# A change to a kernel

A Trainium2 kernel in raw Bass. Each change is traced through the code before it is run; then its result is given, and at the end why.

## The inputs

From the reference program:

~~~python
kernel_name = 'mk_xattn_ffn_d4_seqx_r4_1aedd6'
~~~

The reference program's inputs, by name, type and shape:

~~~text
x: float32 [4, 512, 256]
ctx_512: float32 [4, 512, 128]
L0_xattn_Wk: float32 [256, 256]
L0_xattn_bk: float32 [256]
L0_xattn_Wq: float32 [256, 256]
L0_xattn_bq: float32 [256]
L0_xattn_Wv: float32 [256, 256]
L0_xattn_bv: float32 [256]
L0_xattn_Wck: float32 [128, 256]
L0_xattn_bck: float32 [256]
L0_xattn_Wcq: float32 [256, 256]
L0_xattn_bcq: float32 [256]
L0_xattn_Wcv: float32 [128, 256]
L0_xattn_bcv: float32 [256]
L0_xattn_Wp: float32 [256, 256]
L0_xattn_bp: float32 [256]
L0_ffn_W1: float32 [1024, 256]
L0_ffn_b1: float32 [1024]
L0_ffn_W2: float32 [256, 1024]
L0_ffn_b2: float32 [256]
L1_xattn_Wq: float32 [256, 256]
L1_xattn_bq: float32 [256]
L1_xattn_Wk: float32 [128, 256]
L1_xattn_bk: float32 [256]
L1_xattn_Wv: float32 [128, 256]
L1_xattn_bv: float32 [256]
L1_xattn_Wo: float32 [256, 256]
L1_xattn_bo: float32 [256]
L1_ffn_W1: float32 [1024, 256]
L1_ffn_b1: float32 [1024]
L1_ffn_W2: float32 [256, 1024]
L1_ffn_b2: float32 [256]
L1_ffn_scale: float32 []
L2_xattn_ln1_g: float32 [256]
L2_xattn_ln1_b: float32 [256]
L2_xattn_ln2_g: float32 [256]
L2_xattn_ln2_b: float32 [256]
L2_xattn_a1_wq: float32 [16, 256, 32]
L2_xattn_a1_wk: float32 [16, 256, 32]
L2_xattn_a1_wv: float32 [16, 256, 32]
L2_xattn_a1_li1_w: float32 [512, 256]
L2_xattn_a1_li1_b: float32 [256]
L2_xattn_a1_lnx_g: float32 [256]
L2_xattn_a1_lnx_b: float32 [256]
L2_xattn_a1_lny_g: float32 [256]
L2_xattn_a1_lny_b: float32 [256]
L2_xattn_a1_ln3_g: float32 [256]
L2_xattn_a1_ln3_b: float32 [256]
L2_xattn_a1_li2_w: float32 [256, 1024]
L2_xattn_a1_li2_b: float32 [1024]
L2_xattn_a1_li3_w: float32 [1024, 256]
L2_xattn_a1_li3_b: float32 [256]
L2_xattn_a2_wq: float32 [16, 256, 32]
L2_xattn_a2_wk: float32 [16, 128, 32]
L2_xattn_a2_wv: float32 [16, 128, 32]
L2_xattn_a2_li1_w: float32 [512, 256]
L2_xattn_a2_li1_b: float32 [256]
L2_xattn_a2_lnx_g: float32 [256]
L2_xattn_a2_lnx_b: float32 [256]
L2_xattn_a2_lny_g: float32 [128]
L2_xattn_a2_lny_b: float32 [128]
L2_xattn_a2_ln3_g: float32 [256]
L2_xattn_a2_ln3_b: float32 [256]
L2_xattn_a2_li2_w: float32 [256, 1024]
L2_xattn_a2_li2_b: float32 [1024]
L2_xattn_a2_li3_w: float32 [1024, 256]
L2_xattn_a2_li3_b: float32 [256]
L2_ffn_w1_w: float32 [1024, 256]
L2_ffn_w1_s: float32 [1024]
L2_ffn_w2_w: float32 [1024, 256]
L2_ffn_w2_s: float32 [1024]
L2_ffn_h1_w: float32 [1024, 1024]
L2_ffn_h1_s: float32 [1024]
L2_ffn_h2_w: float32 [1024, 1024]
L2_ffn_h2_s: float32 [1024]
L2_ffn_w3_w: float32 [256, 1024]
L2_ffn_w3_s: float32 [256]
L3_xattn_Wq: float32 [256, 256]
L3_xattn_Wkv: float32 [512, 128]
L3_xattn_Wo: float32 [256, 256]
L3_ffn_gate_w: float32 [1024, 256]
L3_ffn_up_w: float32 [1024, 256]
L3_ffn_down_w: float32 [256, 1024]
L3_ffn_s_in: float32 [1]
L3_ffn_s_in_down: float32 [1]
~~~

## The kernel

This version passes the check below. Parts that the changes do not touch are left out, as marked.

~~~python
from collections import namedtuple
from contextlib import ExitStack
import numpy as np
import concourse.bass as bass
from concourse import mybir
P = 128
B, S, C, CC = 4, 512, 256, 128
HEADS = 16
NT = B * S // P
TB = S // P
KC = C // P
FF = 4 * C
KF = FF // P
# ... lines 14 to 26 left out
        self.sem, self.step, self.value = ctx.enter_context(nc.semaphore(name)), step, 0
    def due(self):
        self.value += self.step
        return Event(self, self.value)
# ... lines 31 to 34 left out
    def wait_ge(self, *events):
        for event in events:
            if event is not None and self.seen.get(event.by, 0) < event.value:
                self.seen[event.by] = event.value
                self.engine.wait_ge(event.by.sem, event.value)
class Banks:
    def __init__(self, aps):
        self.aps, self.free, self.n = aps, [None] * len(aps), 0
    def take(self):
        i = self.n % len(self.aps)
        self.n += 1
        return i, self.aps[i]
# ... lines 47 to 49 left out
Stats = namedtuple("Stats", "tiles t0 t1 ready var root done")
# ... lines 51 to 53 left out
Turn = namedtuple("Turn", "tiles ident bank after mm evac dst dst_low affine temp evac_after mid done")
# ... lines 55 to 67 left out
RowsOut = namedtuple("RowsOut", "at un bank dst after copied spill landing spill_read")
# ... lines 69 to 74 left out
UnitIn = namedtuple("UnitIn", "at un back raw_dram rec_dram after landing")
Divide = namedtuple("Divide", "at un back ot first after done")
ProjectOut = namedtuple("ProjectOut", "ot n t bank after mm weight")
Residual = namedtuple("Residual", "bank dst src after done")
# ... lines 79 to 85 stand in the diff
PickEven = namedtuple("PickEven", "pick lora pair bank after mm dst copy_after done")
Adapt = namedtuple("Adapt", "s w1 w2 w1e w2e even odd odd_cols scale term after w1_done w2_pool w2_vector")
PickInit = namedtuple("PickInit", "pick done")
SplitBlock = namedtuple("SplitBlock", "raw row high low after row_after copied free done")
# ... lines 90 to 96 stand in the diff
Turn16 = namedtuple("Turn16", "pieces qo bank after mm dst copy_after done")
GateUp = namedtuple("GateUp", "at x gate up bank_g bank_u after_g after_u mm_g mm_u hid alpha_g alpha_u hid_after silu done")
Down = namedtuple("Down", "bank hq Dt after mm alpha t done")
Store = namedtuple("Store", "dst src after landing")
# ... lines 101 to 106 left out
def build_program(nc, dram, out):
    ctx = ExitStack()
    with ctx:
        def sb(scope, name, shape, dt=F32):
            return scope.enter_context(nc.sbuf_tensor(name, shape, dt))
        signals = {}
        def due(name):
            if name not in signals:
                signals[name] = Signal(nc, ctx, name)
            return signals[name].due()
        def sem(event):
            return event.by.sem
# ... lines 119 to 128 left out
        add = plan.append
# ... lines 130 to 132 left out
        def load(dst, src, after=()):
# ... lines 134 to 138 left out
        bank_t = [ctx.enter_context(nc.psum_tensor(f"bank_t{i}", [P, 2, 512], F32)) for i in range(3)]
        bank_o = ctx.enter_context(nc.psum_tensor("bank_o", [P, 512], F32))
        bank_m = ctx.enter_context(nc.psum_tensor("bank_m", [P, 512], F32))
        ALL = Banks([bank_t[i][:, c, :] for i in range(3) for c in range(2)] + [bank_o[:, :], bank_m[:, :]])
        X = sb(ctx, "X", [P, NT, C])
        XT = sb(ctx, "XT", [P, B, KC, S])
        ctxT = sb(ctx, "ctxT", [P, B, S])
        xn = sb(ctx, "xn", [P, 2, TB, C])
# ... lines 147 to 150 left out
        ident = sb(ctx, "ident", [P, P])
# ... lines 152 to 158 left out
        x_in = [load(X[:, TB * b:TB * b + TB, :], dram["x"][b].rearrange("(t p) c -> p t c", p=P)) for b in range(B)]
# ... lines 160 to 173 left out
        def add_rows(dst, row, after, op=ALU.add):
# ... lines 175 to 177 left out
        xn_free = [None, None]
        bias_added = [None] * B
        never = lambda t: None
        def turn(tiles, after, evac, dst, dst_low=None, affine=None, temp=None, evac_after=(), ring=None):
            ring = ALL if ring is None else ring
            i_bank, bank = ring.take()
# ... lines 184 to 192 left out
            add(Turn(tiles, ident, bank, [*after, const_ready, free], mm, evac, dst, dst_low, affine, temp,
# ... lines 194 to 196 left out
        def copy_to(dst):
            def evac(b, k, tiles, after, more=()):
                return turn(tiles, after, "vector" if k % 2 else "scalar", dst(b, k), evac_after=more)
            return evac
        def norm_transposed(tile_of, ready, evac, width=C, gate=None, batches=range(B)):
# ... lines 202 to 204 left out
            for b in batches:
                if b == b0 + 1:
                    e_stats = norm_stats(tile_of, ready, TB * b, TB * b1 + TB)
                e_n = normalise([(xn[:, b % 2, i, 0:width], tile_of(TB * b + i), TB * b + i) for i in range(TB)],
                                [e_first if b == b0 else e_stats, xn_free[b % 2]])
                mine = []
                for k in range(width // P):
                    e_t, e_e = evac(b, k, [xn[:, b % 2, i, k * P:(k + 1) * P] for i in range(TB)], [e_n],
                                    [gate(b, e_n)] if gate else [])
                    mine.append(e_e)
                xn_free[b % 2] = e_t
                events.append(mine)
# ... lines 217 to 259 left out
        def attention(tag, scope, D, jobs, project, st, norm=None):
# ... lines 261 to 296 left out
            tiles = Banks([bank_t[i] for i in range(3)])
# ... lines 298 to 335 left out
            def project_stack(un, which):
# ... lines 337 to 340 left out
                mm, e_f, e_h, e_l = due("stack_projected"), due("stack_full"), due("stack_high"), due("stack_low")
# ... lines 342 to 405 left out
            def turn_max_rows(un, e):
                i_bank, bank = misc.take()
                mm, copied = due("rows_turned"), due("rows_copied")
# ... lines 409 to 503 left out
            def feed(upto, most=2):
                fed = []
                for _ in range(most):
                    if n_max[0] < min(upto, len(flat)):
                        un = flat[n_max[0]][0]
                        if len(un.stacked) == un.n_parts:
                            fed.append(smax(*flat[n_max[0]]))
# ... lines 511 to 523 left out
            if norm is not None:
                chores.append(norm.rest)
# ... lines 526 to 529 left out
            while n_max[0] < unit_ticks:
# ... lines 531 to 535 left out
            for un in units:
# ... lines 537 to 541 left out
                for g in range(n_groups):
                    for place, kt in enumerate(key_tiles(un.job["mode"])):
                        parts = []
                        for p in range(at.GP):
                            fed = feed(at_tick + lead + 1)
                            parts.append(probabilities(un, g * at.GP + p, kt, fed))
                            if len(pending) > lag:
                                pending.pop(0)()
# ... lines 550 to 553 left out
                        pending.append(lambda un=un, g=g, kt=kt, place=place, parts=parts: values(
# ... lines 555 to 557 left out
            while pending:
                pending.pop(0)()
            run_all()
        def project_into(dst, Wo, src=None):
            src = dst if src is None else src
            def project(b, OT, n, ready, ring, OT_free, later):
                def step(t):
                    i_bank, bank = ring.take()
                    mm, done = due("out_projected"), due("residual_added")
                    at = slice(TB * b + t, TB * b + t + 2)
                    add(ProjectOut(OT, n, t, bank, [ring.free[i_bank], *ready], mm, Wo))
                    out = Residual(bank, dst[:, at, :], src[:, at, :], [mm, bias_added[b]], done)
# ... lines 570 to 575 left out
        def load_context():
            ctx_tok = xn[:, :, :, :].rearrange("p s t c -> p (s t c)").rearrange("p (t c) -> p t c", c=CC)
            e_in = load(ctx_tok, dram["ctx_512"].rearrange("b (t p) c -> p (b t) c", p=P), xn_free)
            for b in range(B):
                e_t, e_c = turn([ctx_tok[:, TB * b + i, :] for i in range(TB)], [e_in], "scalar", ctxT[:, b, :])
            xn_free[:] = [e_t, e_t]
# ... lines 582 to 588 left out
        def L0_xattn(scope):
# ... lines 590 to 608 left out
            attention("L0", scope, 16, [
                dict(qsrc=xsrc, ksrc=xsrc, Wq=W["Wq"], Wk=W["Wk"], Wv=W["Wv"], bq=bq[:, 0, :], bk=bq[:, 1, :],
                     bv=rows["bv"], mode="causal"),
                dict(qsrc=xsrc, ksrc=csrc, Wq=W["Wcq"], Wk=Wc["Wck"], Wv=Wc["Wcv"], bq=bq[:, 2, :],
                     bk=bq[:, 3, :], bv=rows["bcv"], mode="full")], project_into(X, Wo), st, norm)
        def norm_x(src=None, evac=None, ready=never, **more):
            src = X if src is None else src
# ... lines 616 to 618 left out
        ALL_TERMS = (("high", "high"), ("high", "low"), ("low", "high"))
        def three_passes(stationary, moving, ks, parts=ALL_TERMS):
            return [(stationary(a, k), moving(b, k)) for k in range(ks) for a, b in parts]
        def split_ffn(scope, tag, src, dst, bias, W1, b1, W2, make_w, affine=None, exact=False):
            e_w = []
            xs = [{w: sb(scope, f"{tag}_x{i}_{w}", [P, KC, S], F32R) for w in ("high", "low")} for i in range(2)]
# ... lines 625 to 631 stand in the diff
                n_t[0] += 1
                return i, t32[i][:, :]
            def norm(b):
                e = norm_stats(lambda t: src[:, t, :], never, TB * b, TB * b + TB)
                e_n = normalise([(xn[:, b % 2, i, :], src[:, TB * b + i, :], TB * b + i) for i in range(TB)],
                                [e, xn_free[b % 2]])
                bias_added[b] = add_rows(dst[:, TB * b:TB * b + TB, :], bias, [e_n])
                return e_n
            def turned(b, e_n):
                events = []
                for k in range(KC):
                    tiles = [xn[:, b % 2, i, k * P:(k + 1) * P] for i in range(TB)]
                    high, low = (xs[b % 2][w][:, k, :] for w in ("high", "low"))
                    if affine is None:
                        xn_free[b % 2], e = turn(tiles, [e_n], "split", high, low, evac_after=[x_free[b % 2]])
                    else:
                        i, t = temporary()
                        g, b_ = affine
                        xn_free[b % 2], e = turn(tiles, [e_n], "affine_split", high, low,
                                                 (g[:, k:k + 1], b_[:, k:k + 1]), t, [x_free[b % 2], t_free[i]])
# ... lines 652 to 660 stand in the diff
                    i, t = temporary()
                    mm, gelu = due("hidden_summed"), due("gelu_done")
                    copier = ("scalar", "vector")[m % 2]
                    if copier == "scalar":
                        due("gelu_done")
                    split = due("hidden_split")
                    add(Hidden3(bank, terms, [ALL.free[i_bank], e_w[0], *e_x], mm, t, [mm, t_free[i]], b1[:, m:m + 1],
                                gelu, copier, h["high"][:, m, :], h["low"][:, m, :], [h_free[b % 2]], split))
                    ALL.free[i_bank] = gelu
# ... lines 670 to 704 stand in the diff
            T1, T2 = sb(scope, "L0f_T1", [P, KC, FF], F32R), sb(scope, "L0f_T2", [P, KF, C], F32R)
            scratch = sb(scope, "L0f_scratch", [P, 2, KC * FF])
            th = sb(scope, "L0f_th", [P, 2, 4])
            loads = [weight_load(W1[:, :, :], "L0_ffn_W1_T", KC), weight_load(W2[:, :, :], "L0_ffn_W2_T", KF),
# ... lines 709 to 711 left out
            def ternary(i, W, T, loaded):
                i_bank, bank = ALL.take()
# ... lines 714 to 719 left out
            split_ffn(scope, "L0f", X, X, b2, {"high": T1}, b1, {"high": T2},
                      [lambda: ternary(0, W1, T1, loads[0]), lambda: ternary(1, W2, T2, loads[1])], exact=True)
        def L1_xattn(scope):
# ... lines 723 to 735 left out
            attention("L1", scope, 16, [dict(
                qsrc=lambda b: (XT[:, b, :, :], KC, xt[b]), ksrc=lambda b: (ctxT[:, b:b + 1, :], 1, []),
                Wq=Wq, Wk=Wk, Wv=Wv, bq=bq[:, 0, :], bk=bq[:, 1, :], bv=bv, mode="full")], project_into(X, Wo), st, norm)
        def L1_ffn(scope):
            W1, W2 = sb(scope, "L1f_W1", [P, KC, FF]), sb(scope, "L1f_W2", [P, KF, C])
            b1, b2 = sb(scope, "L1f_b1", [P, KF]), sb(scope, "L1f_b2", [P, C])
            scale = sb(scope, "L1f_scale", [P, 1])
            W1e = [sb(scope, f"L1f_W1e{i}", [P, KC, FF]) for i in range(2)]
            W2e = [sb(scope, f"L1f_W2e{i}", [P, KF, C]) for i in range(2)]
# ... lines 745 to 749 left out
            hT = [sb(scope, f"L1f_hT{i}", [P, KF, S]) for i in range(2)]
            loads = [weight_load(W1[:, :, :], "L1_ffn_W1_T", KC), weight_load(W2[:, :, :], "L1_ffn_W2_T", KF),
# ... lines 752 to 756 left out
            def gate(b, e_n):
                if b not in keep:
                    keep[b] = due("lora_kept")
                    add(Keep(lora[:, b, :], xn[0:32, b % 2, 0, :], [e_n], keep[b]))
# ... lines 761 to 764 left out
            for b in range(B):
                bias_added[b] = add_rows(X[:, TB * b:TB * b + TB, :], b2, [normal_done])
            def prepare(b):
                s = b % 2
                for pair in range(4):
                    i_bank, bank = ALL.take()
                    mm, done = due("even_picked"), due("even_out")
                    add(PickEven(pick, lora[:, b, :], pair, bank, [e_pick, keep[b], ALL.free[i_bank]], mm,
                                 even[s][:, 2 * pair:2 * pair + 2, :].rearrange("p j c -> p (j c)"),
# ... lines 774 to 777 left out
                s_ = Adapt(s, W1, W2, W1e[s], W2e[s], even[s], odd[s], odd_cols, scale, term,
# ... lines 779 to 784 left out
            for b in range(B):
                if b + 1 < B:
                    weights.append(prepare(b + 1))
                w1, w2, e_w1, e_w2 = weights[b]
                for m in range(KF):
                    i_bank, bank = ALL.take()
                    mm, e_h = due("hidden_summed"), due("gelu_done")
                    add(Hidden(bank, w1, XT[:, b, :, :], KC, m, [ALL.free[i_bank], *xt[b], e_w1], mm, ACT.Gelu,
                               hT[b % 2][:, m, :], b1[:, m:m + 1], [mm, h_free[b % 2]], e_h))
                    ALL.free[i_bank] = e_h
                for t in range(TB):
                    i_bank, bank = ALL.take()
                    mm, done = due("output_summed"), due("output_added")
                    add(Output(bank[:, 0:C], hT[b % 2], w2, t, TB * b + t, [ALL.free[i_bank], e_h, *e_w2], mm, X,
                               [mm, bias_added[b]], done))
# ... lines 800 to 806 left out
        def L2_entry_norms(Y, a):
# ... lines 808 to 811 left out
            if a == "a1":
                e = norm_stats(lambda t: X[:, t, :], never)
                e = normalise([(Y[:, t, :], X[:, t, :], t) for t in range(NT)], [e])
            ready = []
            for b in range(B):
# ... lines 817 to 820 left out
                ready.append(add_rows(v, b_, [e_m]))
            return ready
        def L2_attention(scope, a, Y):
# ... lines 824 to 863 left out
            bias_added[:] = [None] * B
# ... lines 865 to 867 left out
        def L2_feed_forward(scope, a, Y, dst):
            t = f"L2f{a}"
            W1, W2 = sb(scope, f"{t}_W1", [P, KC, FF]), sb(scope, f"{t}_W2", [P, KF, C])
            b1, b2 = sb(scope, f"{t}_b1", [P, KF]), sb(scope, f"{t}_b2", [P, C])
            aff, loads = load_affine(scope, t, [f"{a}_ln3_g", f"{a}_ln3_b"])
            loads += [weight_load(W1[:, :, :], f"L2_xattn_{a}_li2_w", KC), weight_load(W2[:, :, :], f"L2_xattn_{a}_li3_w", KF),
# ... lines 874 to 878 left out
            W1s, W2s = ({w: sb(scope, f"{t}_W{i}_{w}", list(W.shape), F32R) for w in ("high", "low")}
                        for i, W in ((1, W1), (2, W2)))
# ... lines 881 to 886 left out
            split_ffn(scope, t, Z, dst, b2, W1s, b1, W2s, [lambda: split_weight(W1s, W1, loads[2]),
                                                           lambda: split_weight(W2s, W2, loads[3])],
                      affine=(aff[:, 0, :], aff[:, 1, :]))
        def L2_xattn():
            with ExitStack() as outer:
# ... lines 892 to 895 left out
                stage(lambda scope: L2_feed_forward(scope, "a2", Y, X))
        def L2_ffn(scope):
            parts = ("high", "low")
            act = [{w: sb(scope, f"L2g_act{i}_{w}", [P, 2, KF, S], F32R) for w in parts} for i in range(2)]
            xs = {w: act[1][w][:, :, 0:KC, :] for w in parts}
            raw = [sb(scope, f"L2g_raw{i}", [P, KF, P]) for i in range(2)]
            wsplit = [{w: sb(scope, f"L2g_w{i}_{w}", [P, KF, P], F32R) for w in parts} for i in range(2)]
            h32, s3 = [ctxT[:, i, :] for i in range(2)], ctxT[:, 2, 0:C]
            sc = sb(scope, "L2g_scales", [P, 4, KF])
            e_small = [load(sc[:, i, :], dram[f"L2_ffn_{n}_s_cols"]) for i, n in enumerate(("w1", "w2", "h1", "h2"))]
            e_small.append(row_load(s3, "L2_ffn_w3_s"))
            one = ([(n, m, KC) for m in range(KF) for n in ("w1", "w2")]
                   + [(n, m, KF) for n in ("h1", "h2") for m in range(KF)] + [("w3", m, KC) for m in range(KF)])
# ... lines 909 to 932 left out
            def passes(terms, after):
                s = Passes(terms, after, due("block_summed"))
                add(s)
                return s.mm
            def layer(src, ks, e_src, dst, e_free, scale, what):
                for m in range(KF):
                    n, w, e_w = next_block()
                    banks = []
                    for b2 in range(2):
                        i_bank, bank = ALL.take()
                        e_mm = passes([(bank, three_passes(lambda a, k: w[a][:, k, :],
                                                           lambda b, k, b2=b2: src[b][:, b2, k, :], ks), True, True)],
                                      [ALL.free[i_bank], e_w, *e_src])
                        banks.append((i_bank, bank, e_mm))
                    block_free[n % 2] = e_mm
                    if what == "gated":
                        n, w_up, e_w = next_block()
                    for b2, (i_bank, bank, e_g) in enumerate(banks):
                        up, e_u = None, None
                        if what == "gated":
                            i_up, up = ALL.take()
                            e_u = e_mm = passes([(up, three_passes(lambda a, k: w_up[a][:, k, :],
                                                                   lambda b, k, b2=b2: src[b][:, b2, k, :], ks),
                                                  True, True)], [ALL.free[i_up], e_w])
# ... lines 957 to 961 left out
                        copied, done = due("hidden_acted"), due("hidden_halves")
                        add(HiddenTile(bank, sc[:, 0 if what == "gated" else scale, m:m + 1],
                                       ACT.Silu if what == "gated" else ACT.Gelu, up, sc[:, 1, m:m + 1], h32[i],
                                       [e_g, h_free[i], *e_small], acted, [e_u], gated,
                                       dst["high"][:, b2, m, :], dst["low"][:, b2, m, :], e_free, copied, done))
                        ALL.free[i_bank] = acted
                        if what == "gated":
                            ALL.free[i_up] = gated
                        e_h = h_free[i] = done
                    if what == "gated":
# ... lines 972 to 991 stand in the diff
                    return turn(tiles, after, "split", xs["high"][:, b % 2, k, :], xs["low"][:, b % 2, k, :],
                                evac_after=[e_free])
                return norm_transposed(lambda t: X[:, t, :], never, evac, batches=range(2 * pair, 2 * pair + 2))
# ... lines 995 to 998 left out
            e_x = [e for mine in xt for e in mine]
            e_out = None
            for pair in range(2):
                e_mm, e_h = layer(xs, KC, e_x, act[0], [e_out], None, "gated")
                e_mm1, e_h1 = layer(act[0], KF, [e_h], act[1], [e_mm], 2, "gelu")
                e_mm, e_h = layer(act[1], KF, [e_h1], act[0], [e_mm1], 3, "gelu")
                if pair == 0:
                    xt = norm_pair(1, e_mm)
                    e_x = [e for mine in xt for e in mine]
                e_out = output(pair, act[0], [e_h])
        def L3_xattn(scope):
# ... lines 1010 to 1020 left out
            bias_added[:] = [None] * B
            attention("L3", scope, 16, [dict(
                qsrc=lambda b: (XT[:, b, :, :], KC, xt[b]), ksrc=lambda b: (ctxT[:, b:b + 1, :], 1, [e_ctx]),
                Wq=Wq, Wk=Wk, Wv=Wv, bq=None, bk=None, bv=None, mode="full")], project_into(X, Wo), st, norm)
        q4 = Stage()
        def L3_ffn(scope):
            Gt, Ut = sb(scope, "L3f_GT", [P, KC, FF], BF16), sb(scope, "L3f_UT", [P, KC, FF], BF16)
            Dt = sb(scope, "L3f_DT", [P, KF, C], BF16)
# ... lines 1029 to 1048 left out
            def push(item, then):
                round_one()
                half.append((item, then))
# ... lines 1052 to 1060 left out
            def transposed(s, qo, pieces, dst, after, copy_after=()):
                for i in range(0, len(pieces), 4):
                    part = pieces[i:i + 4]
                    i_bank, bank = ALL.take()
# ... lines 1065 to 1070 left out
            with ExitStack() as inner:
# ... lines 1072 to 1079 left out
                for i, (n, s_in) in enumerate((("gate", 10), ("up", 10), ("down", 11))):
# ... lines 1081 to 1084 left out
                    def turn_weights(s, qo, e, n=n):
                        if n == "down":
                            for m in range(KC):
                                transposed(s, qo, [m * FF + h * P for h in range(KF)],
                                           lambda j, m=m: Dt[:, 4 * j:4 * j + 4, m * P:(m + 1) * P], [e])
                        else:
                            Wt = Gt if n == "gate" else Ut
                            for k in range(KC):
                                transposed(s, qo, [m * C + k * P for m in range(KF)],
# ... lines 1094 to 1100 left out
            hq = [sb(scope, f"L3f_hq{i}", [P, KF, P], BF16) for i in range(2)]
            e_st = norm_stats(lambda t: X[:, t, :], never)
            xq_free, hid_free, hq_free, x_ready = [None, None], [None, None], [None, None], {}
            def x_part(b):
                e_n = normalise([(xn[:, b % 2, i, :], X[:, TB * b + i, :], TB * b + i) for i in range(TB)],
                                [e_st, xn_free[b % 2]])
                item = quantise(xn[:, b % 2, :, :].rearrange("p t c -> p (t c)"), TB * C, col[:, 10:11], [e_n])
                xn_free[b % 2] = item["read"]
# ... lines 1109 to 1113 left out
            def hidden_part(t, e_x):
# ... lines 1115 to 1165 left out
        def tensor_program(pe):
            e = pe.engine
            def accumulate(out_, terms, first=True, last=True):
                for i, (w, x) in enumerate(terms):
                    mm = e.matmul(out_, w, x, start=first and i == 0, stop=last and i == len(terms) - 1)
                return mm
            for s in plan:
# ... lines 1173 to 1176 left out
                elif kind is Turn:
                    pe.wait_ge(*s.after)
                    for i, tile in enumerate(s.tiles):
                        mm = e.transpose(s.bank[:, i * P:(i + 1) * P], tile, s.ident[:, :])
                    mm.then_inc(sem(s.mm), 1)
                elif kind is ProjectStack:
                    src, ks, _ = s.un.job[s.which + "src"](s.un.b)
# ... lines 1184 to 1187 left out
                elif kind is ProjectValues:
                    src, ks, _ = s.un.job["ksrc"](s.un.b)
# ... lines 1190 to 1221 left out
                elif kind is Scores:
                    if s.smax is not None:
                        m = s.smax
                        st, causal = m.at.st, m.un.job["mode"] == "causal"
                        n_keys = P * (m.qt + 1) if causal else S
# ... lines 1227 to 1236 left out
                    if s.logits is not None:
# ... lines 1238 to 1241 left out
                        for c in range(2):
                            rows, slot = head_rows(st, x.s, c, st.K + 2)
                            mm = e.matmul(x.tile[:, c, q0:S], st.KS[x.un.buf][rows, slot, x.kt * P:(x.kt + 1) * P],
                                          st.QS[x.un.buf][rows, slot, q0:S], start=True, stop=not causal)
# ... lines 1246 to 1249 left out
                elif kind is TurnRows:
                    pe.wait_ge(*s.after)
                    for t in range(TB):
# ... lines 1253 to 1257 left out
                        mm = e.transpose(s.bank[0:n, t * P:(t + 1) * P], rows, ident[:, :])
                    mm.then_inc(sem(s.mm), 1)
                elif kind is Values:
# ... lines 1261 to 1265 left out
                    else:
                        cuts = [(k0 if mode == "causal" else 0, S, False)]
                    heads = [(p, c) for p in range(len(s.parts)) for c in range(2)]
                    for i, (q0, q1, masked) in enumerate(cuts):
                        for p, c in heads:
                            pb, _, i_d, _ = s.parts[p]
# ... lines 1272 to 1281 left out
                elif kind is ProjectOut:
                    pe.wait_ge(*s.after)
                    for i in range(2):
                        at = slice((s.t + i) * P, (s.t + i + 1) * P)
                        mm = accumulate(s.bank[:, i * C:(i + 1) * C],
                                        [(s.ot[:, u, at], s.weight[:, u, :]) for u in range(s.n)])
                    mm.then_inc(sem(s.mm), 1)
                elif kind is Ternary:
# ... lines 1290 to 1298 stand in the diff
                        mm = e.matmul(s.bank[:, j * C:(j + 1) * C], s.pick[:, 2 * s.pair + j, :], s.lora, start=True,
                                      stop=True)
                    mm.then_inc(sem(s.mm), 1)
                elif kind is Hidden:
# ... lines 1303 to 1305 left out
                elif kind is Output:
                    pe.wait_ge(*s.after)
                    accumulate(s.bank, [(s.h[:, m, s.t * P:(s.t + 1) * P], s.weight[:, m, :])
                                        for m in range(KF)]).then_inc(sem(s.mm), 1)
                elif kind is Passes:
                    pe.wait_ge(*s.after)
                    for out_, terms, first, last in s.terms:
                        mm = accumulate(out_, terms, first, last)
# ... lines 1314 to 1324 left out
                elif kind is Down:
                    pe.wait_ge(*s.after)
                    accumulate(s.bank, [(s.hq[:, m, :], s.Dt[:, m, :]) for m in range(KF)]).then_inc(sem(s.mm), 1)
        def vector_program(dve):
            e, step = dve.engine, own["vector"]
            for s in plan:
# ... lines 1331 to 1334 left out
                elif kind is Stats:
                    for t, tile, ready in zip(range(s.t0, s.t1), s.tiles, s.ready):
# ... lines 1337 to 1395 left out
                elif kind is Smax:
                    n_keys = P * (s.qt + 1) if s.un.job["mode"] == "causal" else S
# ... lines 1398 to 1401 left out
                    e.tensor_reduce(neg, s.tile[:, :, 0:n_keys], AX.X, ALU.max, negate=True).then_inc(sem(s.done), 1)
# ... lines 1403 to 1436 left out
                elif kind is Hidden3:
                    if s.copier == "vector":
                        dve.wait_ge(s.gelu, *s.high_after)
                        e.tensor_copy(s.high, s.t).then_inc(step.sem, 1)
                        dve.wait_ge(step.due())
# ... lines 1442 to 1448 stand in the diff
                    dve.wait_ge(s.copied)
                    e.tensor_tensor(s.low, s.src, s.high.bitcast(F32), ALU.subtract).then_inc(sem(s.done), 1)
                elif kind is Adapt:
                    dve.wait_ge(*s.after)
# ... lines 1453 to 1456 left out
                    for k in range(KC):
                        for i in range(LORA_HALF):
                            at = slice(i * C, (i + 1) * C)
# ... lines 1460 to 1463 left out
                    for m in range(1, KF, 2):
# ... lines 1465 to 1471 left out
                        if m < KF - 1:
# ... lines 1473 to 1476 left out
                elif kind is SplitBlock:
# ... lines 1478 to 1482 left out
                    dve.wait_ge(s.copied)
                    e.tensor_tensor(s.low, s.raw, s.high.bitcast(F32), ALU.subtract).then_inc(sem(s.done), 1)
                elif kind is HiddenTile:
                    if s.up is not None:
                        dve.wait_ge(s.acted, *s.up_after)
                        e.scalar_tensor_tensor(out=s.h, in0=s.up, scalar=s.up_scale, in1=s.h, op0=ALU.mult,
# ... lines 1489 to 1497 stand in the diff
                    dve.wait_ge(s.reduced)
                    e.reciprocal(g, c).then_inc(step.sem, 1)
                    dve.wait_ge(step.due())
# ... lines 1501 to 1505 left out
                elif kind is Quantise:
# ... lines 1507 to 1509 left out
                    e.tensor_reduce(am, s.src.rearrange("p (n k) -> p n k", k=BLOCK), AX.X, ALU.max,
# ... lines 1511 to 1547 left out
                elif kind is Down:
                    dve.wait_ge(s.mm)
                    e.scalar_tensor_tensor(out=X[:, s.t, :], in0=s.bank, scalar=s.alpha, in1=X[:, s.t, :], op0=ALU.mult,
# ... lines 1551 to 1553 left out
        def scalar_program(act):
            e = act.engine
            for s in plan:
# ... lines 1557 to 1563 left out
                elif kind is Turn and s.evac not in ("vector", "affine_vector", "both_vector"):
                    act.wait_ge(s.mm, *s.evac_after)
                    if s.evac == "scalar":
                        e.activation(s.dst, s.bank, ACT.Copy).then_inc(sem(s.done), 1)
                    elif s.evac == "split":
                        e.activation(s.dst, s.bank, ACT.Copy).then_inc(sem(s.mid), 1)
# ... lines 1570 to 1585 left out
                elif kind is ValuesOut and s.un.job["bv"] is None:
                    D = s.at.D
                    act.wait_ge(*s.after)
                    e.activation(s.at.st.V[s.i_v][:, s.t0:s.t0 + s.n, :, 0:D],
                                 s.bank[:, 0:s.n * HEADS * D].rearrange("p (t h d) -> p t h d", t=s.n, d=D),
                                 ACT.Copy).then_inc(sem(s.done), 1)
                elif kind is RowsOut:
                    act.wait_ge(*s.after)
                    e.activation(s.dst, s.bank, ACT.Copy).then_inc(sem(s.copied), 1)
                elif kind is Logits:
                    q0 = P * s.kt if s.un.job["mode"] == "causal" else 0
                    act.wait_ge(*s.exp_after)
                    e.activation(s.at.Pr[s.pb][:, :, q0:S], s.tile[:, :, q0:S], ACT.Exp,
                                 scale=s.at.scale).then_inc(sem(s.exp), 1)
                elif kind is CopyGroup:
                    act.wait_ge(*s.after)
                    e.activation(s.raw, bank_o[:, :], ACT.Copy).then_inc(sem(s.done), 1)
# ... lines 1603 to 1605 left out
                                 accum_out=s.th[:, s.i, 0:1]).then_inc(sem(s.abs_done), 1)
                elif kind is Hidden3:
                    act.wait_ge(*s.t_free)
                    e.activation(s.t, s.bank, ACT.Gelu, bias=s.bias).then_inc(sem(s.gelu), 1)
# ... lines 1610 to 1615 stand in the diff
                elif kind is Keep:
                    act.wait_ge(*s.after)
                    e.activation(s.dst, s.src, ACT.Copy).then_inc(sem(s.done), 1)
                elif kind is PickEven:
                    act.wait_ge(*s.copy_after)
                    e.activation(s.dst, s.bank, ACT.Copy).then_inc(sem(s.done), 1)
# ... lines 1622 to 1624 left out
                elif kind is SplitBlock:
# ... lines 1626 to 1630 left out
                    e.activation(s.high, s.raw, ACT.Copy).then_inc(sem(s.copied), 1)
                elif kind is HiddenTile:
# ... lines 1633 to 1635 left out
                    e.activation(s.high, s.h, ACT.Copy).then_inc(sem(s.copied), 1)
                elif kind is Turn16:
                    n = len(s.pieces) * P
                    act.wait_ge(s.mm, *s.copy_after)
                    e.activation(s.dst, s.bank[:, 0:n].rearrange("p (j n) -> p j n", n=P),
                                 ACT.Copy).then_inc(sem(s.done), 1)
# ... lines 1642 to 1644 left out
        def gpsimd_program(pool):
            e, step = pool.engine, own["gpsimd"]
            for s in plan:
# ... lines 1648 to 1651 left out
                elif kind is Constants:
                    e.memset(ident[:, :], 0.0)
# ... lines 1654 to 1658 left out
                    e.affine_select(out=ident[:, :], in_=ident[:, :], compare_op=ALU.not_equal, fill=1.0, base=0,
# ... lines 1660 to 1667 left out
                    e.tensor_copy(ident16[:, :], ident[:, :]).then_inc(sem(s.done), 1)
# ... lines 1669 to 1718 left out
                elif kind is SumsIn:
                    pool.wait_ge(s.landing.before, *s.after)
                    e.dma_start(s.rec[:, :], s.den_dram.rearrange("h (i f) -> (h i) f", f=s.at.st.H * S // P)).then_inc(
                        sem(s.landing.done), 16)
                elif kind is Inverse:
                    pool.wait_ge(s.landing.before, s.done, s.out_after)
                    e.dma_start(s.rec_dram.rearrange("h (i f) -> (h i) f", f=s.at.st.H * S // P), s.rec[:, :]).then_inc(
                        sem(s.landing.done), 16)
                elif kind is UnitIn:
# ... lines 1728 to 1731 left out
                    e.dma_start(s.back[:, 1, :], s.rec_dram.unsqueeze(1).to_broadcast([H, D, S])).then_inc(
# ... lines 1733 to 1788 left out
        def sync_program(sp):
            e = sp.engine
            for s in plan:
# ... lines 1792 to 1811 left out
                elif kind is RowsOut and s.landing is not None:
                    sp.wait_ge(s.landing.before, s.copied, s.spill_read)
# ... lines 1814 to 1866 left out
~~~

## The check

Each version is built for the chip and then run in the instruction-level simulator with its race detector on. The run must end, and the outputs must be finite and agree with the reference within bounds. A version can fail by a data race, a semaphore race, a deadlock, NaN or inf, wrong values, a read of memory that it has not written, or a refusal by the build. The simulator fills memory that was never written with NaN and refuses most reads of bytes that still belong to an earlier tile.

## Change 1, to the kernel above

~~~diff
--- before.py
+++ after.py
@@ -79,7 +79,8 @@
 Hidden = namedtuple("Hidden", "bank weight src ks m after mm func out bias act_after done")
 Output = namedtuple("Output", "bank h weight t at after mm dst add_after done")
 Hidden3 = namedtuple("Hidden3", "bank terms after mm t t_free bias gelu copier high low high_after split")
-Output3 = namedtuple("Output3", "bank terms after mm dst at add_after done")
+OutputT = namedtuple("OutputT", "bank terms after mm t t_free copied")
+TurnAdd = namedtuple("TurnAdd", "t bank after mm dst add_after done")
 Ternary = namedtuple("Ternary", "i w T th scratch after abs_done bank bank_free mm done")
 SplitWeight = namedtuple("SplitWeight", "src high low after copied done")
 Keep = namedtuple("Keep", "dst src after done")
@@ -90,7 +91,7 @@
 Gated = namedtuple("Gated", "bank_g terms_g after_g mm_g bank_u terms_u after_u mm_u")
 HiddenTile = namedtuple("HiddenTile", "bank scale func up up_scale h after acted up_after gated high low copy_after copied done")
 Passes = namedtuple("Passes", "terms after mm")
-AddBank = namedtuple("AddBank", "dst bank after done")
+OutputOut = namedtuple("OutputOut", "t bank after done")
 WeightScale = namedtuple("WeightScale", "w col i s_in maxed reduced done")
 Quantise = namedtuple("Quantise", "src n gs s after inv scaled")
 RoundFp4 = namedtuple("RoundFp4", "s n after q_free rounded done")
@@ -625,7 +626,7 @@
             hs = [{w: sb(scope, f"{tag}_h{i}_{w}", [P, KF, S], F32R) for w in ("high", "low")} for i in range(2)]
             t32 = [sb(scope, f"{tag}_t{i}", [P, S]) for i in range(2)]
             t_free, x_free, h_free, n_t = [None, None], [None, None], [None, None], [0]
-            w_moving = ALL_TERMS[:1] + ALL_TERMS[2:] if exact else ALL_TERMS
+            out_T, out_free = [sb(scope, f"{tag}_outT{i}", [P, S])[:, :] for i in range(KC)], [None] * KC
             w_stationary = ALL_TERMS[:2] if exact else ALL_TERMS
             def temporary():
                 i = n_t[0] % 2
@@ -652,9 +653,11 @@
                         t_free[i] = e
                     events.append(e)
                 return events
-            def hidden(b, e_x):
+            def hidden(b, e_x, to_turn):
                 h = hs[b % 2]
                 for m in range(KF):
+                    if m == 2 and to_turn:
+                        turn_out(*to_turn.pop(0))
                     i_bank, bank = ALL.take()
                     terms = three_passes(lambda a, k: W1[a][:, k, m * P:(m + 1) * P],
                                          lambda x, k: xs[b % 2][x][:, k, :], KC, w_stationary)
@@ -670,35 +673,45 @@
                     e_h = t_free[i] = split
                 x_free[b % 2] = mm
                 return e_h
-            def output(b, e_h, tiles=range(TB)):
-                for t in tiles:
-                    at, tile_at = TB * b + t, slice(t * P, t * P + P)
-                    i_bank, bank = ALL.take()
-                    terms = three_passes(lambda x, m: hs[b % 2][x][:, m, tile_at], lambda a, m: W2[a][:, m, :], KF,
-                                         w_moving)
-                    mm, done = due("output_summed"), due("output_added")
-                    add(Output3(bank[:, 0:C], terms, [ALL.free[i_bank], e_w[1], e_h], mm, dst, at,
-                                [mm, bias_added[b]], done))
-                    ALL.free[i_bank] = done
+            def output(b, e_h, c):
+                i_bank, bank = ALL.take()
+                terms = three_passes(lambda a, m: W2[a][:, m, c * P:(c + 1) * P], lambda x, m: hs[b % 2][x][:, m, :], KF,
+                                     w_stationary)
+                mm, copied = due("output_summed"), due("output_out")
+                add(OutputT(bank, terms, [ALL.free[i_bank], e_w[1], e_h], mm, out_T[c], [mm, out_free[c]], copied))
+                ALL.free[i_bank] = copied
                 h_free[b % 2] = mm
+                return b, c, copied
+            def turn_out(b, c, copied):
+                i_bank, bank = ALL.take()
+                mm, done = due("output_turned"), due("output_added")
+                add(TurnAdd(out_T[c], bank, [ALL.free[i_bank], copied], mm,
+                            dst[:, TB * b:TB * b + TB, c * P:(c + 1) * P], [mm, bias_added[b]], done))
+                ALL.free[i_bank], out_free[c] = done, mm
             e_x, behind = turned(0, norm(0)), None
             e_w.append(make_w[0]())
             if exact:
                 e_w.append(make_w[1]())
             e_first = norm(1)
+            to_turn = []
             for b in range(B):
-                e_h = hidden(b, e_x)
+                e_h = hidden(b, e_x, to_turn)
                 e_n = e_first if b == 0 else norm(b + 1) if b + 1 < B else None
                 if b == 0 and not exact:
                     e_w.append(make_w[1]())
                 if behind:
-                    output(*behind, range(0, TB // 2))
+                    to_turn.append(output(*behind, 0))
                 if e_n:
                     e_x = turned(b + 1, e_n)
                 if behind:
-                    output(*behind, range(TB // 2, TB))
+                    to_turn.append(output(*behind, 1))
+                    turn_out(*to_turn.pop(0))
                 behind = (b, e_h)
-            output(*behind)
+            to_turn.append(output(*behind, 0))
+            turn_out(*to_turn.pop(0))
+            to_turn.append(output(*behind, 1))
+            turn_out(*to_turn.pop(0))
+            turn_out(*to_turn.pop(0))
         def L0_ffn(scope):
             W1, W2 = sb(scope, "L0f_W1", [P, KC, FF]), sb(scope, "L0f_W2", [P, KF, C])
             b1, b2 = sb(scope, "L0f_b1", [P, KF]), sb(scope, "L0f_b2", [P, C])
@@ -972,20 +985,29 @@
                         block_free[n % 2] = e_mm
                 return e_mm, e_h
             def output(pair, src, e_src):
-                banks = [ALL.take() for _ in range(2 * TB)]
+                banks = [ALL.take() for _ in range(2 * KC)]
                 for m in range(KF):
                     n, w, e_w = next_block()
                     for i, (i_bank, bank) in enumerate(banks):
-                        at = slice(i % TB * P, i % TB * P + P)
-                        e_mm = passes([(bank[:, 0:C], [(src[b][:, i // TB, m, at],
-                                                        w[a][:, 0:KC, :].rearrange("p k n -> p (k n)"))
-                                                       for a, b in ALL_TERMS], m == 0, m == KF - 1)],
+                        e_mm = passes([(bank, three_passes(lambda a, k: w[a][:, i % KC, :],
+                                                           lambda b, k: src[b][:, i // KC, m, :], 1), m == 0, m == KF - 1)],
                                       [e_w, *e_src] + ([ALL.free[i_bank]] if m == 0 else []))
                     block_free[n % 2] = e_mm
+                out_T = [xn[:, i // KC, 2 * (i % KC):2 * (i % KC) + 2, :].rearrange("p t c -> p (t c)") for i in range(2 * KC)]
+                copies = []
                 for i, (i_bank, bank) in enumerate(banks):
-                    done = due("output_added")
-                    add(AddBank(X[:, 2 * TB * pair + i, :], bank[:, 0:C], [e_mm], done))
+                    copied = due("output_out")
+                    add(OutputOut(out_T[i], bank, [e_mm, xn_free[i // KC]], copied))
+                    ALL.free[i_bank] = copied
+                    copies.append(copied)
+                for i in range(2 * KC):
+                    i_bank, bank = ALL.take()
+                    mm, done = due("output_turned"), due("output_added")
+                    at = 2 * TB * pair + TB * (i // KC)
+                    add(TurnAdd(out_T[i], bank, [ALL.free[i_bank], copies[i]], mm,
+                                X[:, at:at + TB, i % KC * P:(i % KC + 1) * P], [mm], done))
                     ALL.free[i_bank] = done
+                    xn_free[i // KC] = mm
                 return e_mm
             def norm_pair(pair, e_free):
                 def evac(b, k, tiles, after, more=()):
@@ -1290,9 +1312,14 @@
                     pe.wait_ge(s.bank_free, s.abs_done)
                     e.matmul(s.bank[:, 0:1], ones[:, :], s.th[:, s.i, 0:1], start=True,
                              stop=True).then_inc(sem(s.mm), 1)
-                elif kind in (Hidden3, Output3):
+                elif kind in (Hidden3, OutputT):
                     pe.wait_ge(*s.after)
                     accumulate(s.bank, s.terms).then_inc(sem(s.mm), 1)
+                elif kind is TurnAdd:
+                    pe.wait_ge(*s.after)
+                    for i in range(TB):
+                        mm = e.transpose(s.bank[:, i * P:(i + 1) * P], s.t[:, i * P:(i + 1) * P], ident[:, :])
+                    mm.then_inc(sem(s.mm), 1)
                 elif kind is PickEven:
                     pe.wait_ge(*s.after)
                     for j in range(2):
@@ -1442,7 +1469,10 @@
                     else:
                         dve.wait_ge(Event(s.gelu.by, s.gelu.value + 1))
                     e.tensor_tensor(s.low, s.t, s.high.bitcast(F32), ALU.subtract).then_inc(sem(s.split), 1)
-                elif kind in (Output3, Output):
+                elif kind is TurnAdd:
+                    dve.wait_ge(*s.add_after)
+                    e.tensor_tensor(s.dst, s.dst, s.bank.rearrange("p (t c) -> p t c", c=P), ALU.add).then_inc(sem(s.done), 1)
+                elif kind is Output:
                     dve.wait_ge(*s.add_after)
                     e.tensor_tensor(s.dst[:, s.at, :], s.dst[:, s.at, :], s.bank, ALU.add).then_inc(sem(s.done), 1)
                 elif kind is SplitWeight:
@@ -1489,9 +1519,6 @@
                                                op1=ALU.mult).then_inc(sem(s.gated), 1)
                     dve.wait_ge(s.copied)
                     e.tensor_tensor(s.low, s.h, s.high.bitcast(F32), ALU.subtract).then_inc(sem(s.done), 1)
-                elif kind is AddBank:
-                    dve.wait_ge(*s.after)
-                    e.tensor_tensor(s.dst, s.dst, s.bank, ALU.add).then_inc(sem(s.done), 1)
                 elif kind is WeightScale:
                     c, g, al = (s.col[:, 3 * s.i + i:3 * s.i + i + 1] for i in range(3))
                     e.tensor_reduce(g, s.w, AX.X, ALU.max, apply_absolute_value=True).then_inc(sem(s.maxed), 1)
@@ -1610,6 +1637,12 @@
                     if s.copier == "scalar":
                         act.wait_ge(s.gelu, *s.high_after)
                         e.activation(s.high, s.t, ACT.Copy).then_inc(sem(s.gelu), 1)
+                elif kind is OutputOut:
+                    act.wait_ge(*s.after)
+                    e.activation(s.t, s.bank, ACT.Copy).then_inc(sem(s.done), 1)
+                elif kind is OutputT:
+                    act.wait_ge(*s.t_free)
+                    e.activation(s.t, s.bank, ACT.Copy).then_inc(sem(s.copied), 1)
                 elif kind is SplitWeight:
                     act.wait_ge(*s.after)
                     e.activation(s.high, s.src, ACT.Copy).then_inc(sem(s.copied), 1)
~~~

### Trace

1. Hunks in order.
- Tuples: `Output3` becomes `OutputT` and `TurnAdd`; `AddBank` becomes `OutputOut`.
- `split_ffn` buffers: `out_T`, two tiles [128, 512] fp32, with `out_free`; `w_moving` goes.
- `hidden`: at m == 2 it may emit a `turn_out`.
- `output`/`turn_out`: weights become stationary, the bank is copied to `out_T[c]`, turned into a second bank and added to `dst`. Signals are `output_summed`, `output_out`, `output_turned`, `output_added`.
- `L2_ffn.output`: 4 accumulation banks instead of 8, copies into `xn`, 4 turn banks, adds into X, `xn_free` updated.
- PE, vector and scalar programs: branches for the new kinds; `AddBank` removed.

2. Operands of `OutputT`. The stationary is `W2[a][:, m, c * P:(c + 1) * P]`, [128 hidden, 128 output columns]. The moving operand is `hs[b % 2][x][:, m, :]`, [128, 512]. A matmul gives lhsT.T @ rhs, so the bank holds [128 output columns, 512 tokens], 2 KiB, one bank exactly. Is a missing `low` key used in the exact case? `w_stationary` is `ALL_TERMS[:2]`, (high, high) and (high, low), with `a` first; W2 is asked only for "high", which `{"high": T2}` has. The old moving form used (high, high) and (low, high) with x first, so the sums are the same. In the non-exact case all three terms are used.

3. Turning back. `e.transpose(s.bank[:, i * P:(i + 1) * P], s.t[:, i * P:(i + 1) * P], ident[:, :])` gives tokens i*128.. on partitions and output columns along the free dimension. The add views the bank as [128, 4, 128] against `dst[:, TB * b:TB * b + TB, c * P:(c + 1) * P]`, also [128, 4, 128]. Tile TB*b+i is token tile i. Indices agree. Each fp32 transpose may clear its bank's bits, as in `Turn`; nothing accumulates there, so earlier quarters keep their data, as the Trainium skill's PSUM page says that only bits are cleared. The add has one PSUM input and one SBUF input and writes fp32 to SBUF: legal on the vector engine.

4. The `to_turn` queue by hand.
- b=0: empty, `behind` None.
- b=1: `hidden` sees an empty list. output(0,0) is appended, then output(0,1); one pop turns (0,0). List: [(0,1)].
- b=2: at m=2 (0,1) is turned. output(1,0) waits `out_free[0]`, the turn of (0,0); output(1,1) waits `out_free[1]`, the turn of (0,1). (1,0) is turned.
- b=3: the same one batch later; (2,1) is left.
- Tail: output(3,0) waits for the turn of (2,0); (2,1) is turned; output(3,1) waits `out_free[1]`, just set by it; then (3,0) and (3,1) are turned.

Eight outputs and eight turns, none popped from an empty list, and no `out_T[c]` overwritten before its turn is emitted.

5. Does `out_T` race? Writer: scalar, `act.wait_ge(*s.t_free)` where t_free is `[mm, out_free[c]]`. Reader: PE, whose wait list is `[ALL.free[i_bank], copied]`. `copied` is on the activation itself and the turn's `mm` is on the last transpose. RAW and WAR both carry semaphores. First use has None, which `wait_ge` skips.

6. Banks in `split_ffn`. The accumulation bank is read only by scalar, and `ALL.free[i_bank] = copied` names that read. The turn bank is read only by vector, and `ALL.free[i_bank], out_free[c] = done, mm` frees it after the add. In `hidden`, `turn_out` takes its bank before the Hidden3 bank, and `mm, gelu` are drawn afterwards, so plan order and due order match for each signal.

7. Can the engines lock? Each wait must name an item earlier in the plan, or an earlier engine's part of the same item. PE's TurnAdd waits on `copied`, emitted earlier. Vector's TurnAdd at m=2 waits on PE's turn, which needs scalar's OutputT copy from before; that needs PE sums placed before. `out_free` is always an earlier turn. The order is acyclic.

8. Other hazards in `split_ffn`. `h_free[b % 2] = mm` is overwritten by the c=1 sum; `hidden` for b+2 comes after both, and both sums are on PE with c=1 the later. The X add waits `bias_added[b]`; `norm(b)` sets that from e_n, so the raw rows have been read. The two column halves of dst are disjoint. Norms in L0 for later batches read other token tiles.

9. Semaphore ownership: `output_out` is incremented by scalar only (OutputT and OutputOut), `output_turned` and `output_summed` by PE only, `output_added` by vector only. Due order is add order in all of them.

10. `L2_ffn.output`, m loop. Four banks: i=0..3 gives batch i // 2 and column half i % 2. Terms are `w[a][:, i % KC, :]`, [128, 128], with `src[b][:, i // KC, m, :]`, [128, 512]. `three_passes` with ks=1 evaluates the lambdas on the spot, so late binding of i does nothing. The old moving view `p k n -> p (k n)` places half k at columns k*128, so block k is that half. Start occurs at m=0 and first term, stop at m=7 and last term; each group has its own bank, so no bits are cleared under another group. `block_free` takes the last `e_mm` after all four.

11. Copies into `xn`. i=0: [:, 0, 0:2, :]; 1: [:, 0, 2:4, :]; 2 and 3: the same in slot 1. Each is 2*256 = 512 contiguous elements. Is `xn` still being read by the second pair's norm? `norm_pair(1, e_mm)` is emitted before `output(0, ...)`, and each batch ends with `xn_free[b % 2] = e_t`, the turn's event for the last k on in-order PE. OutputOut waits `xn_free[i // KC]`, and all four copies are emitted before the second loop changes that list. Those turns had waited on e_n, so the earlier writes are ordered too. The copy also waits `e_mm`, the last pass over all banks.

12. Second loop: `ALL.take()` follows four held banks in a ring of eight, so the next four are distinct, each with its own free event. The adds go to `at` = 8*pair + 4*(i // 2): pair 0 gives 0, 0, 4, 4; pair 1 gives 8, 8, 12, 12. `xn_free` becomes the turn's `mm`, which pair 1's copies and the later stage's `normalise` or `load_context` honour. X of batches 2 and 3 is what the second norm read; pair 0 does not write it. The returned `e_mm` is still the last pass, which is what frees `act[0]`; the turns read `xn`, not `act`.

13. Space. `out_T` adds 4,096 bytes. For the L2 feed-forward, printed tiles: W1, W2 16,384; split weights 32,768; xs 16,384; hs 65,536; t32 4,096; out_T 4,096; b1 and b2 1,056; total 140,320. Globals X, XT, ctxT, xn, ident: 16,384+16,384+8,192+8,192+512 = 49,664. Y, if a separate tile, 16,384. Sum 206,368 of about 212,992 bytes, leaving 6,624. The unprinted globals, the affine columns and the place of Z are left out. The passing L2_ffn prints act 131,072, raw 8,192, wsplit 16,384, scales 128, with globals 205,440, so the unprinted globals are at most 7,552. The bound does not quite close the case, yet nothing printed shows an overflow. L0 is lower: scratch, T and W 49,152, and no Y.

14. Weighing. The riskiest new access is scalar's overwrite of `xn`, closed by `[e_mm, xn_free[i // KC]]`. Ordering, shapes and values all close; the left-out share of SBUF and the left-out stage boundary are the remaining doubts. The forecast is a pass, with a build refusal for space as the main alternative.

Verdict before the run: it passes the check (chance of passing: 86 in 100).

### Result

The version passed the check. It also gave the right result on a Trainium2 chip.

## Why change 1 passed

A near version failed with a data race:

~~~text
RaceCondition: Single-core race (core 0)
WRITE(L0f_outT1) without proper synchronization with prior op READ(L0f_outT1) which is PE instruction #2607, but this WRITE is only synchronized with PE instructions through #2606.
Prior Instruction I-5275 :  PE Matmult wait:S[output_out]>=6 out=[dt.float32@bank_t2_set+512:[[1024, 128], [1, 128]]] in=[dt.float32@ident_set:[[128, 128], [1, 128]], dt.float32@L0f_outT1_set:[[512, 128], [1, 128]]] start_tensor_calc=True stop_tensor_calc=True is_transpose=True tile_size=(128, 128) tile_position=(0, 0) 
[cut]
~~~

From that version to this one:

~~~diff
--- before.py
+++ after.py
@@ -708,7 +708,9 @@
                     turn_out(*to_turn.pop(0))
                 behind = (b, e_h)
-            to_turn += [output(*behind, c) for c in range(KC)]
-            while to_turn:
-                turn_out(*to_turn.pop(0))
+            to_turn.append(output(*behind, 0))
+            turn_out(*to_turn.pop(0))
+            to_turn.append(output(*behind, 1))
+            turn_out(*to_turn.pop(0))
+            turn_out(*to_turn.pop(0))
         def L0_ffn(scope):
             W1, W2 = sb(scope, "L0f_W1", [P, KC, FF]), sb(scope, "L0f_W2", [P, KF, C])
~~~

The easiest place to break is the reuse of `out_T[1]` at the tail of `split_ffn`. The scalar copy of an `OutputT` waits on `[mm, out_free[c]]`, and `out_free[c]` is read when `output` is called, so the earlier turn of that tile must already have been emitted. After the loop the pair (2,1) is still in `to_turn`. This version calls `turn_out(*to_turn.pop(0))` between `output(*behind, 0)` and `output(*behind, 1)`; that sets `out_free[1]` to the turn of (2,1).

The near version built both outputs first, in `to_turn += [output(*behind, c) for c in range(KC)]`. Output (3,1) then held only the turn of (1,1), while the turn of (2,1) stood behind it on PE. The message agrees: the prior read of `L0f_outT1` is a transpose waiting for `output_out` >= 6, and the sixth copy is (2,1). The write is covered only through PE #2606, likely the end of the sum for (3,1), and #2607 is that transpose.

The deciding rule comes from the code and the message: an overwrite by another engine needs a wait that covers the last reader, and a free event captured before that reader is emitted does not name it.

The trace in hindsight. The forecast was right. Step 4 decided it, with step 5: it ran the queue through the tail and found that "output(3,1) waits `out_free[1]`, just set by it". Recounted: eight outputs, eight turns, and 206,368 and 205,440 bytes all hold. Step 13 rested on unprinted globals and affine columns, and step 12 on an unprinted stage boundary. The pass settles that the build finds space and that the simulator sees no race there; the chip run gave the right result.

To carry over. When a change delays the reads of a reused buffer through a queue, run the drain after the loop by hand, and check that each overwrite captures its free event only after the last pending reader of that buffer has been emitted.
